# A change to a kernel

A Trainium2 kernel in Tile for eight cores. Each change is traced through the code before it is run; then its result is given, and at the end why.

## The inputs

From the reference program:

~~~python
kernel_name = 'mk_macaron_d1_jaxref_r4_6ff480'
_drawn_inputs = setup_float32
def setup_float32(seed: int=0):
    np.random.seed(seed)
    _w = jnp.asarray
    def _L0_attn_setup():
        import jax, jax.numpy as jnp
        import numpy as np
        B, L, D_INNER, D_STATE, DT_RANK = (4, 256, 512, 16, 128)
        key = jax.random.key(0)
        ks = jax.random.split(key, 4)
        x = jax.random.normal(ks[0], (B, L, D_INNER), dtype=jnp.float32)
        W_x = jax.random.normal(ks[1], (DT_RANK + 2 * D_STATE, D_INNER), dtype=jnp.float32) * 0.02
        W_dt = jax.random.uniform(ks[2], (D_INNER, DT_RANK), dtype=jnp.float32, minval=-0.1, maxval=0.1)
        b_dt = jax.random.normal(ks[3], (D_INNER,), dtype=jnp.float32) * 0.02
        A_log = jnp.log(jnp.tile(jnp.arange(1, D_STATE + 1, dtype=jnp.float32)[None, :], (D_INNER, 1)))
        D_param = jnp.ones((D_INNER,), dtype=jnp.float32)
        return {'x': x, 'W_x': W_x, 'W_dt': W_dt, 'b_dt': b_dt, 'A_log': A_log, 'D_param': D_param}
    _L0_attn_in = _L0_attn_setup()
    def _L0_ffn_setup():
        import jax, jax.numpy as jnp
        import numpy as np
        EPS = 1e-08
        def _quantize(w):
            gamma = jnp.mean(jnp.abs(w))
            return jnp.clip(jnp.round(w / (gamma + EPS)), -1.0, 1.0)
        def _bitlinear(x, w):
            return jnp.matmul(x, _quantize(w).T)
        key = jax.random.key(0)
        k1, k2, k3, k4 = jax.random.split(key, 4)
        d, h = (512, 1408)
        x = jax.random.normal(k1, (4, 512, d), dtype=jnp.float32)
        w1 = jax.random.normal(k2, (h, d), dtype=jnp.float32)
        w2 = jax.random.normal(k3, (h, d), dtype=jnp.float32)
        w3 = jax.random.normal(k4, (d, h), dtype=jnp.float32)
        return {'x': x, 'w1': w1, 'w2': w2, 'w3': w3}
    _L0_ffn_in = _L0_ffn_setup()
    _d = {'L0_attn_x': _L0_attn_in['x'], 'L0_attn_W_x': _L0_attn_in['W_x'], 'L0_attn_W_dt': _L0_attn_in['W_dt'], 'L0_attn_b_dt': _L0_attn_in['b_dt'], 'L0_attn_A_log': _L0_attn_in['A_log'], 'L0_attn_D_param': _L0_attn_in['D_param'], 'L0_ffn_w1': _L0_ffn_in['w1'], 'L0_ffn_w2': _L0_ffn_in['w2'], 'L0_ffn_w3': _L0_ffn_in['w3']}
    _x0 = _d['L0_attn_x']
    _d['L0_attn_x'] = jax.random.normal(jax.random.fold_in(jax.random.key(0), 1), (1, 2048, 512), dtype=_x0.dtype)
    del _x0
    return _d
def setup_float32(seed=0):
    import zlib
    import numpy as np
    out = dict(_drawn_inputs(seed))
    spreads = {'L0_attn_D_param': (1.0, 0.6)}
    factors = {'L0_attn_W_x': 8.0, 'L0_attn_W_dt': 8.0, 'L0_attn_b_dt': 34.483, 'L0_attn_A_log': 8.0}
    for name, (base, spread) in spreads.items():
        noise = np.random.default_rng([zlib.crc32(name.encode()), seed]).standard_normal(out[name].shape)
        drawn = base * np.exp(spread * noise) if base else spread * noise
        out[name] = jnp.asarray(drawn.astype(out[name].dtype))
    for name, factor in factors.items():
        out[name] = (out[name] * factor).astype(out[name].dtype)
    return out
def setup_inputs():
    return {k: jnp.asarray(v).astype(jnp.bfloat16) for k, v in setup_float32(0).items()}
~~~

## The kernel

This version passes the check below.

~~~python
from concourse import mybir
from concourse import bass
A = mybir.ActivationFunctionType
O = mybir.AluOpType
F = mybir.dt.float32
B = mybir.dt.bfloat16
AX = mybir.AxisListType
E = mybir.EngineType
GROUPS = [list(range(8))]
ALL = ("core_a", "core_b", "hbm")
L, D, NS, R, H = 2048, 512, 16, 128, 1408
CS = [128, 128]
NT = sum(CS)
KH = H // 128
PEJ = 3
LN_EPS = 1e-5
Q_EPS = 1e-8
def input_shard_spec():
    return {
        "L0_ffn_w1": (ALL, None),
        "L0_ffn_w2": (ALL, None),
        "L0_ffn_w3": (ALL, None),
        "L0_attn_A_log": (ALL, None),
    }
def kernel(tc, ins, outs):
    nc = tc.nc
    V, S, P, T, SP = nc.vector, nc.scalar, nc.gpsimd, nc.tensor, nc.sync
    x, out = ins["L0_attn_x"], outs[0]
    base = [sum(CS[:c]) for c in range(len(CS))]
    with (
        tc.sbuf_pool(name="const", bufs=1) as cp,
        tc.sbuf_pool(name="work", bufs=2) as wp,
        tc.psum_pool(name="ps", bufs=2) as pp,
    ):
        def bank(name):
            return pp.tile([128, 512], F, name=name, tag="tp")
        def mmbank(name):
            return pp.tile([128, 512], F, name=name, tag="mm")
        def wide(name):
            return pp.tile([128, 1024], F, name=name, tag="bc")
        ms = tc.manual_schedule(engines={E.PE, E.DVE, E.Activation, E.Pool})
        ms.__enter__()
        setup = tc.sbuf_pool(name="setup", bufs=1)
        sp = setup.__enter__()
        w12 = sp.tile([88, 2, 2, D], B, name="w12")
        w3 = sp.tile([64, H], B, name="w3")
        w3s = sp.tile([128, H // 2], B, name="w3s")
        SP.dma_start(out=w12[:, 0], in_=ins["L0_ffn_w1"][:, :].rearrange("(q j) d -> j q d", q=2))
        S.dma_start(out=w12[:, 1], in_=ins["L0_ffn_w2"][:, :].rearrange("(q j) d -> j q d", q=2))
        SP.dma_start(out=w3s[:], in_=ins["L0_ffn_w3"][:, :].rearrange("d (i f) -> (d i) f", i=2))
        SP.dma_start(out=w3[:], in_=ins["L0_ffn_w3"][:, :])
        S.preload_act_table(A.Exp)
        pid = SP.partition_id()
        xt = []
        for c, n in enumerate(CS):
            t = cp.tile([128, D], B, name=f"xt{c}")
            SP.dma_start(out=t[0:n], in_=x[0, bass.ds(pid * n + 8 * base[c], n), :])
            xt.append(t)
        wx = sp.tile([128, D], B, name="wx")
        wx2 = sp.tile([32, D], B, name="wx2")
        SP.dma_start(out=wx[:], in_=ins["L0_attn_W_x"][0:128, :])
        SP.dma_start(out=wx2[:], in_=ins["L0_attn_W_x"][128:160, :])
        wdt = sp.tile([128, 4, 128], B, name="wdt")
        SP.dma_start(out=wdt[:], in_=ins["L0_attn_W_dt"][:, :].rearrange("(k p) r -> p k r", p=128))
        bdt = cp.tile([1, D], B, name="bdt")
        SP.dma_start(out=bdt[:], in_=ins["L0_attn_b_dt"][None, :])
        dpar = sp.tile([1, D], B, name="dpar")
        SP.dma_start(out=dpar[:], in_=ins["L0_attn_D_param"][None, :])
        al = sp.tile([128, 8], B, name="al")
        SP.dma_start(out=al[:], in_=ins["L0_attn_A_log"][:, :].rearrange("(j d) n -> (d n) j", j=8))
        acc = cp.tile([128, 4], F, name="acc")
        V.memset(acc[:], 0.0)
        one = cp.tile([128, 128], B, name="one")
        onef = sp.tile([128, 128], F, name="onef")
        V.memset(one[:], 1.0)
        V.memset(onef[:], 1.0)
        ident = cp.tile([128, 128], B, name="ident")
        nident = sp.tile([128, 128], B, name="nident")
        hident = sp.tile([128, 128], B, name="hident")
        P.affine_select(out=ident[:], in_=one[:], compare_op=O.is_equal, fill=0.0, base=0,
                        pattern=[[-1, 128]], channel_multiplier=1)
        V.tensor_scalar(nident[:], ident[:], -1.0, None, O.mult)
        V.tensor_scalar(hident[:], ident[:], 0.5, None, O.mult)
        mhalf = cp.tile([128, 1], F, name="mhalf")
        P.memset(mhalf[:], -0.5)
        wsrc = cp.tile([128, 512], B, name="wsrc")
        V.memset(wsrc[:], 1.0)
        n_warm = [0]
        def warm(times):
            n_warm[0] += 1
            ps = mmbank(f"warm{n_warm[0]}")
            for _ in range(times):
                T.matmul(ps[:], one[:], wsrc[:], start=True, stop=True)
        warm(7)
        V.tensor_reduce(acc[0:88, 0:1], w12[:, 0].rearrange("j q d -> j (q d)"), op=O.add, axis=AX.X,
                        apply_absolute_value=True)
        junk = sp.tile([88, 2 * D], B, name="junk")
        junk3 = sp.tile([128, H // 4], B, name="junk3")
        S.activation(junk[:], w12[:, 1].rearrange("j q d -> j (q d)"), A.Abs, accum_out=acc[0:88, 1:2])
        V.tensor_reduce(acc[:, 2:3], w3s[:, 0:352], op=O.add, axis=AX.X, apply_absolute_value=True)
        S.activation(junk3[:], w3s[:, 352:704], A.Abs, accum_out=acc[:, 3:4])
        accg = cp.tile([128, 8, 4], F, name="accg")
        with tc.collective(replica_groups=GROUPS, shared_outs=[accg[:]], sems=1) as cc:
            (recv,) = cc.sems
            inc = cc.remote_dma_broadcast_einops(accg[:], acc[:], remote_sem=recv, repeat="R p f -> S p R f")
            cc.wait_inc(recv, inc, acquire=[accg[:]])
        def norm_stats(src_ap, n, name):
            st = wp.tile([128, 6], F, name=name + "st", tag="lnst", bufs=3)
            mv = wp.tile([128, 2], F, name=name + "mv", tag="lnmv", bufs=4)
            V.bn_stats(st[0:n], src_ap)
            V.bn_aggr(mv[0:n], st[0:n])
            ve = wp.tile([128, 1], F, name=name + "ve", tag="lnve", bufs=4)
            V.tensor_scalar(ve[0:n], mv[0:n, 1:2], LN_EPS, None, O.add)
            rs = wp.tile([128, 1], F, name=name + "rs", tag="lnrs", bufs=4)
            P.tensor_tensor(rs[0:n], ve[0:n], mhalf[0:n], O.pow)
            return mv, rs
        def norm_apply(src_ap, mv, rs, n, name):
            xn = wp.tile([128, D], B, name=name + "xn", tag="lnxn")
            V.tensor_scalar(xn[0:n], src_ap, mv[0:n, 0:1], rs[0:n], O.subtract, O.mult)
            return xn
        acct = cp.tile([128, 4], F, name="acct")
        V.tensor_reduce(acct[:], accg[:].rearrange("p r f -> p f r"), op=O.add, axis=AX.X)
        psg = bank("ps_g")
        T.matmul(psg[:, 0:4], onef[:], acct[:], start=True, stop=False)
        T.matmul(psg[:, 2:3], onef[:], acct[:, 3:4], start=False, stop=True)
        thr = cp.tile([128, 3], F, name="thr")
        nthr = cp.tile([128, 3], F, name="nthr")
        up = cp.tile([128, 2], F, name="up")
        V.tensor_scalar(thr[:], psg[:, 0:3], 0.5 / (H * D), 0.5 * Q_EPS, O.mult, O.add)
        V.tensor_scalar(up[:, 0:1], thr[:, 1:2], 1.0 + 2.0 ** -23, None, O.mult)
        V.tensor_scalar(up[:, 1:2], thr[:, 1:2], -1.0 - 2.0 ** -23, None, O.mult)
        V.tensor_scalar(nthr[:], thr[:], -1.0, None, O.mult)
        mp = sp.tile([88, 2, 2, D], B, name="mp")
        mn = sp.tile([88, 2, 2, D], B, name="mn")
        mp3 = sp.tile([64, H], B, name="mp3")
        mn3 = sp.tile([64, H], B, name="mn3")
        WT = cp.tile([128, 8, 2, 8, 88], B, name="WT")
        W3T = cp.tile([128, KH, 8, 64], B, name="W3T")
        src = [[sp.tile([128, 4, 88], B, name=f"src{q}{w}") for w in range(2)] for q in range(2)]
        src3 = sp.tile([128, KH, 64], B, name="src3")
        w3v = w3[:].rearrange("d (r q j) -> d q r j", r=8, q=2)
        wps = [wide(f"ps_w{q}") for q in range(2)]
        def quant(w, q):
            if w == 0:
                V.tensor_scalar(mp[:, 0, q], w12[:, 0, q], thr[0:88, 0:1], None, O.is_gt)
                V.tensor_scalar(mn[:, 0, q], w12[:, 0, q], nthr[0:88, 0:1], None, O.is_lt)
            else:
                S.activation(mp[:, 1, q], w12[:, 1, q], A.Sign, bias=up[0:88, 1:2])
                S.activation(mn[:, 1, q], w12[:, 1, q], A.Sign, bias=up[0:88, 0:1])
        def turn(w, q):
            pv = wps[q][:].rearrange("p (k j) -> p k j", j=128)
            ia, ib = ((ident, nident), (hident, hident))[w]
            for dk in range(4):
                o = pv[:, w * 4 + dk, 0:88]
                sl = slice(dk * 128, (dk + 1) * 128)
                T.matmul(o, mp[:, w, q, sl], ia[0:88, 0:88], start=True, stop=False)
                T.matmul(o, mn[:, w, q, sl], ib[0:88, 0:88], start=False, stop=True)
            if w == 0:
                V.tensor_copy(src[q][w][:], pv[:, 0:4, 0:88])
            else:
                S.activation(src[q][w][:], pv[:, 4:8, 0:88], A.Copy)
        def quant3(q):
            sl = slice(q * 704, (q + 1) * 704)
            V.tensor_scalar(mp3[:, sl].rearrange("d (r j) -> d r j", r=8), w3v[:, q], thr[0:64, 2:3], None, O.is_gt)
            V.tensor_scalar(mn3[:, sl].rearrange("d (r j) -> d r j", r=8), w3v[:, q], nthr[0:64, 2:3], None, O.is_lt)
        def transposed(xn, n, name):
            ps = bank(name + "psT")
            pv = ps[:].rearrange("p (k t) -> p k t", k=4)[:, :, 0:n]
            for k in range(4):
                T.matmul(pv[:, k], xn[0:n, k * 128:(k + 1) * 128], ident[0:n, 0:n], start=True, stop=True)
            xT = wp.tile([128, 4, 128], B, name=name + "T", tag="xT", bufs=len(CS) + 1)
            S.activation(xT[:, :, 0:n], pv, A.Copy)
            return xT
        wbc = cp.tile([128, 4, 2, 8, 16], B, name="wbc")
        wdtT = sp.tile([128, D], B, name="wdtT")
        wc = cp.tile([128, 4, D], B, name="wc")
        a0 = cp.tile([128, 8], F, name="a0")
        aneg = cp.tile([128, 8], F, name="aneg")
        Dbc = cp.tile([128, D], F, name="Dbc")
        ones_w = sp.tile([128, 64, 16], B, name="ones_w")
        seldt = cp.tile([128, PEJ * 8, 16], B, name="seldt")
        seldx = cp.tile([128, PEJ * 8, 16], B, name="seldx")
        seldt_f = seldt[:].rearrange("p a b -> p (a b)")
        seldx_f = seldx[:].rearrange("p a b -> p (a b)")
        sums = cp.tile([128, 8], B, name="sums")
        tmps = sp.tile([128, 8], B, name="tmps")
        state = cp.tile([128, 8], F, name="state")
        def small():
            ps = bank("ps_wx2")
            for k in range(4):
                T.matmul(ps[:, k * 32:(k + 1) * 32], wx2[:, k * 128:(k + 1) * 128], ident[0:32, 0:32], start=True, stop=True)
            pv = ps[:, 0:128].rearrange("p (k b n) -> p k b n", k=4, b=2)
            S.activation(wbc[:, :, :, 0], pv, A.Copy)
            for i in range(1, 8):
                P.tensor_copy(wbc[:, :, :, i], wbc[:, :, :, 0])
            yield
            ps = bank("ps_wdt")
            for k in range(4):
                T.matmul(ps[:, k * 128:(k + 1) * 128], wdt[:, k], ident[:], start=True, stop=True)
            S.activation(wdtT[:], ps[:], A.Copy)
            for k in range(4):
                yield
                ps = bank(f"ps_wc{k}")
                T.matmul(ps[:], wx[:, k * 128:(k + 1) * 128], wdtT[:], start=True, stop=True)
                if k % 2:
                    S.activation(wc[:, k], ps[:], A.Copy)
                else:
                    V.tensor_copy(wc[:, k], ps[:])
            yield
            S.activation(a0[:], al[:], A.Exp)
            V.tensor_scalar(aneg[:], a0[:], -1.0, None, O.mult)
            ps = bank("ps_D")
            T.matmul(ps[:], one[0:1, :], dpar[:], start=True, stop=True)
            S.activation(Dbc[:], ps[:], A.Copy)
            P.memset(ones_w[:], 1.0)
            P.affine_select(out=seldt[:], in_=ones_w[:, 0:PEJ * 8], compare_op=O.is_equal, fill=0.0, base=0,
                            pattern=[[-1, PEJ * 8], [0, 16]], channel_multiplier=1)
            P.affine_select(out=seldx[:], in_=ones_w[:, 0:PEJ * 8], compare_op=O.is_equal, fill=0.0, base=-64,
                            pattern=[[-1, PEJ * 8], [0, 16]], channel_multiplier=1)
            P.affine_select(out=tmps[:], in_=one[:, 0:8], compare_op=O.is_ge, fill=0.0, base=0,
                            pattern=[[-16, 8]], channel_multiplier=1)
            P.affine_select(out=sums[:], in_=tmps[:], compare_op=O.is_ge, fill=0.0, base=15,
                            pattern=[[16, 8]], channel_multiplier=-1)
            yield
        with tc.collective(replica_groups=GROUPS, shared_outs=[WT[:], W3T[:]], sems=6) as cc:
            def send(q, w):
                sem = cc.sems[2 * q + w]
                dst = WT[:, w * 4:w * 4 + 4, q]
                inc = cc.remote_dma_broadcast_einops(dst, src[q][w][:], remote_sem=sem, repeat="R p k f -> S p k R f")
                cc.wait_inc(sem, inc, acquire=[dst])
            def send3(i, a, b):
                inc = cc.remote_dma_broadcast_einops(W3T[:, a:b], src3[:, a:b], remote_sem=cc.sems[4 + i],
                                                     repeat="R p k f -> S p k R f")
                cc.wait_inc(cc.sems[4 + i], inc, acquire=[W3T[:, a:b]])
            quant(0, 0)
            quant(1, 0)
            turn(0, 0)
            send(0, 0)
            quant(0, 1)
            turn(1, 0)
            send(0, 1)
            turn(0, 1)
            send(1, 0)
            l1 = [norm_stats(xt[0][0:CS[0]], CS[0], "l10")]
            quant(1, 1)
            warm(2)
            turn(1, 1)
            send(1, 1)
            xn = norm_apply(xt[0][0:CS[0]], *l1[0], CS[0], "l10")
            x1T = [transposed(xn, CS[0], "l10")]
            quant3(0)
            quant3(1)
            small_steps = small()
            next(small_steps)
            next(small_steps)
            ps = wide("ps_w3")
            pv = ps[:, 0:704].rearrange("p (k j) -> p k j", j=64)
            for k in range(KH):
                sl = slice(k * 128, (k + 1) * 128)
                T.matmul(pv[:, k], mp3[:, sl], ident[0:64, 0:64], start=True, stop=False)
                T.matmul(pv[:, k], mn3[:, sl], nident[0:64, 0:64], start=False, stop=True)
            S.activation(src3[:, 0:6], pv[:, 0:6], A.Copy)
            send3(0, 0, 6)
            V.tensor_copy(src3[:, 6:11], pv[:, 6:11])
            send3(1, 6, 11)
            for c in range(1, len(CS)):
                l1.append(norm_stats(xt[c][0:CS[c]], CS[c], f"l1{c}"))
        WTf = WT[:].rearrange("p k q r j -> p k (q r j)")
        W3Tf = W3T[:].rearrange("p k r d -> p k (r d)")
        class Ffn:
            def __init__(self, xT, c, name, groups):
                self.xT, self.n, self.name, self.groups = xT, CS[c], name, groups
                self.per = 256 // self.n
                self.st, self.todo, self.done, self.po = {}, [], 0, None
            def mm(self, g, bank_of=mmbank):
                n, per, kk = self.n, self.per, self.groups[g]
                ps = bank_of(f"{self.name}p{g}")
                pv = ps[:, 0:512].rearrange("p (w f) -> p w f", w=2)[:, :, 0:per * n].rearrange("p w (i t) -> p w i t", i=per)
                for i, k in enumerate(kk):
                    for w in range(2):
                        for dk in range(4):
                            T.matmul(pv[:, w, i], WTf[:, w * 4 + dk, k * 128:(k + 1) * 128], self.xT[:, dk, 0:n],
                                     start=(dk == 0), stop=(dk == 3))
                self.st[g] = pv
            def act(self, g):
                n, kk, pv = self.n, self.groups[g], self.st[g]
                th = wp.tile([128, 256], F, name=f"{self.name}th{g}", tag="th", bufs=3)
                thv = th[:, 0:len(kk) * n].rearrange("p (i t) -> p i t", t=n)
                S.activation(thv, pv[:, 0, 0:len(kk)], A.Tanh, scale=0.5)
                self.st[g] = (pv, thv)
            def hd(self, g):
                n, kk = self.n, self.groups[g]
                pv, thv = self.st.pop(g)
                h = wp.tile([128, 256], B, name=f"{self.name}hd{g}", tag="hd", bufs=14)
                hv = h[:, 0:len(kk) * n].rearrange("p (i t) -> p i t", t=n)
                V.scalar_tensor_tensor(hv, thv, 1.0, pv[:, 1, 0:len(kk)], O.add, O.mult)
                self.todo += [(k, hv[:, i]) for i, k in enumerate(kk)]
            def project(self, keep=0):
                if self.po is None:
                    self.po = bank(self.name + "o")
                while len(self.todo) > keep:
                    k, hk = self.todo.pop(0)
                    T.matmul(self.po[0:self.n], hk, W3Tf[:, k], start=(self.done == 0), stop=(self.done == KH - 1))
                    self.done += 1
            def steps(self, proj, first=0):
                G = len(self.groups)
                for g in range(first, G + 2):
                    if g < G:
                        self.mm(g)
                        self.act(g)
                    if proj and self.todo:
                        self.project()
                    if 1 <= g <= G and g - 1 in self.st:
                        self.hd(g - 1)
                    yield
        def groups_of(c):
            per = 256 // CS[c]
            return [list(range(g, min(g + per, KH))) for g in range(0, KH, per)]
        first = [[0, 1], [2, 3], [4], [5, 6], [7, 8], [9, 10]] if CS[0] > 85 else groups_of(0)
        f1 = [Ffn(x1T[0], 0, "f10", first)]
        for g in range(3):
            f1[0].mm(g)
            f1[0].act(g)
            if g:
                f1[0].hd(g - 1)
        for k in range(3):
            next(small_steps)
        f1[0].hd(2)
        for _ in small_steps:
            pass
        for c in range(1, len(CS)):
            n = CS[c]
            xn = norm_apply(xt[c][0:n], *l1[c], n, f"l1{c}")
            x1T.append(transposed(xn, n, f"l1{c}"))
            f1.append(Ffn(x1T[c], c, f"f1{c}", groups_of(c)))
        for g in range(3, len(first)):
            f1[0].mm(g)
            f1[0].act(g)
            if g > 3:
                f1[0].hd(g - 1)
        f1[0].hd(len(first) - 1)
        setup.__exit__(None, None, None)
        deep = tc.sbuf_pool(name="deep", bufs=3, reuse_waits="tile")
        dp = deep.__enter__()
        fronts, skips = {}, {}
        def skip(c):
            n = CS[c]
            xd, u, x1 = skips[c]
            P.tensor_tensor(xd[0:n], u[0:n], Dbc[0:n], O.mult)
            P.tensor_tensor(xd[0:n], xd[0:n], x1[0:n], O.add)
        def front(c, fast=False):
            n = CS[c]
            if fast:
                f1[c].project()
                S.preload_act_table(A.Softplus)
                yield
            po = f1[c].po
            x1 = cp.tile([128, D], F, name=f"x1{c}")
            V.scalar_tensor_tensor(x1[0:n], po[0:n], 0.25, xt[c][0:n], O.mult, O.add)
            yield
            mv, rs = norm_stats(x1[0:n], n, f"l2{c}")
            yield
            u = wp.tile([128, D], B, name=f"u{c}", tag="u")
            V.tensor_scalar(u[0:n], x1[0:n], mv[0:n, 0:1], rs[0:n], O.subtract, O.mult)
            yield
            uT = transposed(u, n, f"l2{c}")
            yield
            pdt = bank(f"psdt{c}")
            for dk in range(4):
                T.matmul(pdt[0:n], uT[:, dk, 0:n], wc[:, dk], start=(dk == 0), stop=False)
            T.matmul(pdt[0:n], one[0:1, 0:n], bdt[:], start=False, stop=True)
            pb = bank(f"psbc{c}")
            pv = pb[:, 0:256].rearrange("p (b t) -> p b t", b=2)[:, :, 0:n]
            for b in range(2):
                for dk in range(4):
                    T.matmul(pv[:, b], wbc[:, dk, b].rearrange("p i n -> p (i n)"), uT[:, dk, 0:n],
                             start=(dk == 0), stop=(dk == 3))
            yield
            dd = wp.tile([128, 8, 2, 64], B, name=f"dd{c}", tag="dd")
            if not fast:
                S.preload_act_table(A.Softplus)
            S.activation(dd[0:n, :, 0], pdt[0:n].rearrange("p (s d) -> p s d", s=8), A.Softplus)
            S.preload_act_table(A.Exp)
            bc = wp.tile([128, 2, n], B, name=f"bc{c}", tag=f"bcsrc{c}", bufs=1)
            if fast:
                V.tensor_copy(bc[:], pv)
            else:
                S.activation(bc[:], pv, A.Copy)
            bcg = cp.tile([128, 2, 8, n], B, name=f"bcg{c}")
            dg = cp.tile([128, 8, n], B, name=f"dg{c}")
            with tc.collective(replica_groups=GROUPS, shared_outs=[bcg[:], dg[:]], sems=2) as cc:
                inc = cc.remote_dma_broadcast_einops(bcg[:], bc[:], remote_sem=cc.sems[0], repeat="R p b t -> S p b R t")
                cc.wait_inc(cc.sems[0], inc, acquire=[bcg[:]])
                yield
                V.tensor_tensor(dd[0:n, :, 1], dd[0:n, :, 0], u[0:n].rearrange("p (s d) -> p s d", s=8), O.mult)
                yield
                ds = wp.tile([128, 8, n], B, name=f"ds{c}", tag=f"ds{c}", bufs=1)
                for h in range(2):
                    pw = bank(f"psdd{c}{h}")
                    pwv = pw[:].rearrange("p (s t) -> p s t", s=4)[:, :, 0:n]
                    for s in range(4):
                        T.matmul(pwv[:, s], dd[0:n, h * 4 + s].rearrange("p a b -> p (a b)"), ident[0:n, 0:n],
                                 start=True, stop=True)
                    if fast and h == 0:
                        V.tensor_copy(ds[:, 0:4], pwv)
                    else:
                        S.activation(ds[:, h * 4:h * 4 + 4], pwv, A.Copy)
                yield
                inc = cc.remote_dma_broadcast_einops(dg[:], ds[:], remote_sem=cc.sems[1], rearrange="R p S t -> S p R t")
                cc.wait_inc(cc.sems[1], inc, acquire=[dg[:]])
            xd = cp.tile([128, D], F, name=f"xd{c}")
            skips[c] = (xd, u, x1)
            dd_ = nc.dram_tensor(f"dgd{c}", [128, 8, n], B)
            SP.dma_start(out=dd_[:], in_=dg[:])
            fronts[c] = (xd, bcg, dg, dd_[:].rearrange("(k c) r t -> k c (r t)", k=2))
            yield
        def flat(ap):
            return ap.rearrange("p r t -> p (r t)")
        live, reps, dx1 = {}, {}, []
        def by_pe(c, j):
            return c == 0 and j < PEJ
        def fetch(c, j):
            if by_pe(c, j):
                return
            m = 8 * CS[c]
            rep = dp.tile([128, 2, m], B, name=f"rep{c}{j}", tag="rep")
            for k in range(2):
                SP.dma_start(out=rep[:, k], in_=fronts[c][3][k, 8 * j:8 * j + 8].unsqueeze(1).to_broadcast([8, 16, m]))
            reps[c, j] = rep
        def pre(c, j, late=False):
            n = CS[c]
            m = 8 * n
            _, bcg, dg, _ = fronts[c]
            da = dp.tile([128, m], F, name=f"da{c}{j}", tag="da")
            db = dp.tile([128, m], B, name=f"db{c}{j}", tag="db")
            if by_pe(c, j):
                sl = slice(j * 128, (j + 1) * 128)
                px = wide(f"px{c}{j}")
                pd = wide(f"pd{c}{j}")
                halves = lambda t: t[:].rearrange("p (i t) -> p i t", i=2)[:, :, 0:m // 2]
                hv = lambda ap: ap.rearrange("p (i t) -> p i t", i=2)
                for i in range(2):
                    T.matmul(halves(px)[:, i], seldx_f[:, sl], flat(dg[:])[:, i * m // 2:(i + 1) * m // 2], start=True, stop=True)
                for i in range(2):
                    T.matmul(halves(pd)[:, i], seldt_f[:, sl], flat(dg[:])[:, i * m // 2:(i + 1) * m // 2], start=True, stop=True)
                if j == 0:
                    V.tensor_tensor(hv(db[:]), halves(px), hv(flat(bcg[:, 0])), O.mult)
                    S.activation(hv(da[:]), halves(pd), A.Exp, scale=aneg[:, j:j + 1])
                else:
                    dx = dp.tile([128, m], B, name=f"dx{c}{j}", tag="dx", bufs=2)
                    S.activation(hv(dx[:]), halves(px), A.Copy)
                    if late:
                        dx1.append((db, dx, bcg))
                    else:
                        P.tensor_tensor(db[:], dx[:], flat(bcg[:, 0]), O.mult)
                    S.activation(hv(da[:]), halves(pd), A.Exp, scale=aneg[:, j:j + 1])
            else:
                rep = reps.pop((c, j))
                S.activation(da[:], rep[:, 0], A.Exp, scale=aneg[:, j:j + 1])
                P.tensor_tensor(db[:], rep[:, 1], flat(bcg[:, 0]), O.mult)
            live[c, j] = (da, db)
        def scan(c, j):
            m = 8 * CS[c]
            da, db = live[c, j]
            h = dp.tile([128, m], B, name=f"h{c}{j}", tag="h")
            V.tensor_tensor_scan(h[:], da[:], db[:], 0.0 if c == 0 else state[:, j:j + 1], O.mult, O.add)
            live[c, j] = h
        def weigh(c, j):
            m = 8 * CS[c]
            h = live[c, j]
            z = dp.tile([128, m], B, name=f"z{c}{j}", tag="z")
            V.tensor_tensor(z[:], h[:], flat(fronts[c][1][:, 1]), O.mult)
            if c + 1 < len(CS):
                S.activation(state[:, j:j + 1], h[:, m - 1:m], A.Copy)
            live[c, j] = z
        pys = {}
        def reduce_n(c, j):
            n = CS[c]
            if j == 0:
                pys[c] = bank(f"py{c}")
            pyv = pys[c][:].rearrange("p (r d) -> p r d", r=8)
            z = live.pop((c, j))
            for r in range(8):
                T.matmul(pyv[0:n, r, j * 8:(j + 1) * 8], z[:, r * n:(r + 1) * n], sums[:], start=True, stop=True)
        def back(c, tail=False):
            n = CS[c]
            ys = wp.tile([128, 8, 64], B, name=f"ys{c}", tag="ys")
            S.activation(ys[0:n], pys[c][0:n].rearrange("p (r d) -> p r d", r=8), A.Copy)
            yg = wp.tile([128, 8, 64], B, name=f"yg{c}", tag="yg")
            with tc.collective(replica_groups=GROUPS, shared_outs=[yg[0:n]], sems=1) as cc:
                inc = cc.remote_dma_broadcast_einops(yg[0:n], ys[0:n], remote_sem=cc.sems[0], rearrange="R p S d -> S p R d")
                cc.wait_inc(cc.sems[0], inc, acquire=[yg[0:n]])
            if tail:
                warm(14)
            yield
            yield
            yield
            x2 = cp.tile([128, D], F, name=f"x2{c}")
            V.tensor_tensor(x2[0:n], yg[0:n].rearrange("p r d -> p (r d)"), fronts[c][0][0:n], O.add)
            yield
            mv, rs = norm_stats(x2[0:n], n, f"l3{c}")
            yield
            xn = norm_apply(x2[0:n], mv, rs, n, f"l3{c}")
            yield
            xT = transposed(xn, n, f"l3{c}")
            yield
            o = Ffn(xT, c, f"f2{c}", groups_of(c))
            yield from o.steps(True)
            fin = wp.tile([128, D], B, name=f"fin{c}", tag="fin")
            V.scalar_tensor_tensor(fin[0:n], o.po[0:n], 0.25, x2[0:n], O.mult, O.add)
            fg = wp.tile([128, 8, D], B, name=f"fg{c}", tag="fg")
            with tc.collective(replica_groups=GROUPS, shared_outs=[fg[0:n]], sems=1) as cc:
                inc = cc.remote_dma_broadcast_einops(fg[0:n], fin[0:n], remote_sem=cc.sems[0], repeat="R p d -> S p R d")
                cc.wait_inc(cc.sems[0], inc, acquire=[fg[0:n]])
            SP.dma_start(out=out[0, 8 * base[c]:8 * (base[c] + n), :].rearrange("(r p) d -> p r d", p=n), in_=fg[0:n])
        def run(gen):
            for _ in gen:
                pass
        stage = front(0, fast=True)
        nx = f1[1]
        G1 = len(nx.groups)
        next(stage)
        nx.mm(0)
        next(stage)
        next(stage)
        nx.mm(1)
        next(stage)
        next(stage)
        next(stage)
        nx.mm(2, wide)
        next(stage)
        nx.act(0)
        next(stage)
        nx.hd(0)
        next(stage)
        nx.act(1)
        nx.hd(1)
        nx.mm(3, wide)
        nx.act(2)
        nx.hd(2)
        nx.mm(4)
        nx.act(3)
        nx.mm(5)
        next(stage)
        nx.hd(3)
        nx.act(4)
        nx.hd(4)
        nx.act(5)
        nx.hd(5)
        def ahead():
            for c in range(1, len(CS)):
                if c > 1:
                    yield from f1[c].steps(False)
                    f1[c].project()
                    yield
                yield from front(c)
        order = [(c, j) for c in range(len(CS)) for j in range(8)]
        todo = [ahead()]
        def bg(times):
            for _ in range(times):
                for g in todo:
                    next(g, None)
        def need(i):
            if i < len(order) and order[i][0] not in fronts:
                while order[i][0] not in fronts:
                    next(todo[0])
        for k in range(PEJ, PEJ + 1):
            fetch(*order[k])
        pre(*order[0])
        pre(*order[1], late=True)
        nx.project()
        for i, (c, j) in enumerate(order):
            need(i + 3)
            if i + 3 < len(order):
                fetch(*order[i + 3])
            if i + 2 < len(order):
                pre(*order[i + 2])
            scan(c, j)
            if i == 0:
                db, dx, bcg = dx1.pop()
                V.tensor_tensor(db[:], dx[:], flat(bcg[:, 0]), O.mult)
            if c and j == 1:
                skip(c - 1)
            if i == len(order) - 2:
                skip(c)
            if i:
                bg(1)
                weigh(*order[i - 1])
                bg(1)
                reduce_n(*order[i - 1])
                if order[i - 1][1] == 7:
                    todo.append(back(order[i - 1][0]))
                bg(1)
        weigh(*order[-1])
        reduce_n(*order[-1])
        for g in todo:
            run(g)
        run(back(len(CS) - 1, tail=True))
        deep.__exit__(None, None, None)
        ms.__exit__(None, None, None)
~~~

## The check

Each version is built for the chip and then run in the instruction-level simulator with its race detector on. The run must end, and the outputs must be finite and agree with the reference within bounds. A version can fail by a data race, a semaphore race, a deadlock, NaN or inf, wrong values, a read of memory that it has not written, or a refusal by the build. The simulator fills memory that was never written with NaN and refuses most reads of bytes that still belong to an earlier tile. Tile gives a tile its slot at its first write; tiles of one tag take their slots in the order in which the code first writes them, while other ready work may be reordered; a deadlock over slots is found when the kernel is built.

## Change 1, to the kernel above

~~~diff
--- before.py
+++ after.py
@@ -9,7 +9,7 @@
 GROUPS = [list(range(8))]
 ALL = ("core_a", "core_b", "hbm")
 L, D, NS, R, H = 2048, 512, 16, 128, 1408
-CS = [128, 128]
+CS = [128, 96, 32]
 NT = sum(CS)
 KH = H // 128
 PEJ = 3
~~~

### Trace

1. The diff has one hunk: `CS = [128, 128]` becomes `[128, 96, 32]`. It alters `base` (0, 128, 224), the `n` of every chunk after the first, `len(CS)`, the set of group lists, the length of `order` (24), the `xT` count (4), and a third tile in per-chunk tags such as `u`, `dd`, `lnxn`, `ys`, `fin`. It also adds a third front and back in the tags `tp` and `mm`.

2. Rows: `pid * n + 8 * base[c]` gives pid·128, 1024 + pid·96 and 1792 + pid·32. The last core ends at 1792 + 224 + 32 = 2048. The output ranges match, so nothing overlaps.

3. FFN shapes: `256 // n` gives 2, 2 and 8. Chunk 1 gets six groups, so the hard-coded `nx.mm(0)`..`nx.mm(5)` covers k = 0..10. Chunk 2 gets [0..7] and [8..10]. The largest `th`/`hd` use is 8·32 = 256 columns, the tile width. One w half is 256 fp32, and both fill one 2 KiB bank.

4. When does the third front run? `front(1)` takes nexts 1 to 9 of `ahead()`. `f1[2].steps(False)` takes 10 to 13 (G + 2 = 4), `project` takes 14, and `front(2)` takes 15 to 23. With three `bg(1)` per trip from i = 1, nexts 16 to 18 fall at i = 6 and next 23 at i = 8. `fronts[2]` therefore exists well before `need(16)` at i = 13.

5. Does PSUM tag `tp` starve? From i = 1, `pys[0]` holds one slot of two. The others pass through the second in turn: `po`, transpose, `pdt`, `pb`, `psdd`. `pb` waits for the Softplus that reads `pdt`, and Softplus does not need `pb`, so no cycle forms. `front(2)` ends at i = 8, just as `back(0)` starts. `back(0)` takes 16 nexts and ends at i = 13, before `back(1)` starts at i = 16. At most `pys` and one other tile are live; closed.

6. `hd` has 14 slots for 6 + 6 + 2 first-FFN tiles, and chunk 0's are already projected. `x1T` holds three of four `xT` slots. `l20T` takes the fourth, and later transposes reuse slots whose matmuls precede them.

7. Tag `u`: `u = wp.tile([128, D], B, name=f"u{c}", tag="u")` names no bufs, so it has the pool's two. `u0` and `u1` fill them. `u2` is first written by `V.tensor_scalar(u[0:n], ...)` at next 17, in trip i = 6. Has `u0` been released by then?

8. The last reader of `u0` is not in `front(0)`. `skips[c] = (xd, u, x1)` keeps it for `P.tensor_tensor(xd[0:n], u[0:n], Dbc[0:n], O.mult)`, called by `if c and j == 1: skip(c - 1)`. `order[9]` is (1,1), so `skip(0)` is issued on Pool at i = 9. The DVE write of `u2` at i = 6 must wait for that Pool read.

9. Can Pool reach `skip(0)` while DVE stands at `u2`? Inside `tc.manual_schedule(engines={E.PE, E.DVE, E.Activation, E.Pool})` the two engines are taken in code order. Before `skip(0)`, Pool has the `db` products of `pre(*order[8])` at i = 6 through `pre(*order[11])` at i = 9. `db` comes from `dp` with bufs=3, so `db` of `order[11]` needs the slot of `order[8]`. That slot is released by `scan(1,0)` at i = 8.

10. `scan(1,0)` is a DVE `tensor_tensor_scan`, behind the `u2` write of i = 6. The loop is: `u2` (DVE) waits for `skip(0)` (Pool), behind the `db` product of `order[11]` (Pool), which waits for `scan(1,0)` (DVE), behind `u2`. Only two chunks existed before, so no third `u` was written.

11. Could an earlier release save it? `skip(0)` has only the one call site, at i = 9, so the reader cannot be dropped. If Pool work were freely reordered, `skip(0)` would have its inputs early and could run. The manual schedule over Pool speaks against that.

12. Remaining places: `dd`, `lnxn`, `ys`, `yg` have readers ahead of the third writer. `state` is written by `weigh(1, j)` after `scan(1, j)` reads it and before `scan(2, j)`. The added SBUF is a few row-wide tiles: `xt2`, `x1`, `xd`, `x2` and one `xT`.

13. Forecast: the slot cycle through `u` and `db` arises on every run of this engine order, and it is met while the kernel is being built. The arithmetic would otherwise be sound, so a deadlock is expected. The remaining doubt is how strictly the manual schedule holds Pool to code order.

Verdict before the run: it deadlocks (chance of passing: 8 in 100).

### Result

The version deadlocked.

~~~text
concourse.bass_interp.DeadlockException: Deadlock detected!
Tile u2_1058 (needed by I-1059, InstTensorScalarPtr from kernel.py::364) is waiting for a slot of tag 'u' of pool 'work' (bufs=2); all of that tag's slots are held by u0_570, u1_792.
Tile rep14_1167 (needed by I-1168, InstDMACopy from kernel.py::428) is waiting for a slot of tag 'rep' of pool 'deep' (bufs=3); all of that tag's slots are held by rep11_1038, rep12_1075, rep13_1123.
If the tiles on a line above must be live at the same time, raise bufs= for their tag or give some of them another tag.
Core 0, ins I-1069, InstMatmult from kernel.py::170 deadlocked waiting for instruction I-1059, InstTensorScalarPtr from kernel.py::364 to complete in instruction I-1069
Core 0, ins I-1070, InstMatmult from kernel.py::170 deadlocked waiting for instruction I-1059, InstTensorScalarPtr from kernel.py::364 to complete in instruction I-1070
Core 0, ins I-1070, InstMatmult from kernel.py::170 deadlocked waiting for instruction I-1069, InstMatmult from kernel.py::170 to start in instruction I-1070
Core 0, ins I-1071, InstMatmult from kernel.py::170 deadlocked waiting for instruction I-1070, InstMatmult from kernel.py::170 to start in instruction I-1071
Core 0, ins I-1072, InstMatmult from kernel.py::170 deadlocked waiting for instructi
~~~

## Trying a fix

Steps 7 to 10 found it: `u2_1058` waits on tag `u` (bufs=2), held by `u0_570` and `u1_792`. `rep14` likely follows, since its slot needs a later `pre`. Three `u` slots break the cycle without moving `skip`. The message is cut after I-1071.

~~~diff
--- before.py
+++ after.py
@@ -361,5 +361,5 @@
             mv, rs = norm_stats(x1[0:n], n, f"l2{c}")
             yield
-            u = wp.tile([128, D], B, name=f"u{c}", tag="u")
+            u = wp.tile([128, D], B, name=f"u{c}", tag="u", bufs=len(CS))
             V.tensor_scalar(u[0:n], x1[0:n], mv[0:n, 0:1], rs[0:n], O.subtract, O.mult)
             yield
~~~

Each of the three chunks gets its own `u` slot, so the DVE write of `u2` no longer waits for `skip(0)`. The cost is 1 KiB per partition on an estimated 175 KiB, within the usable 208. Remaining risks are a hidden fault in the 96-row and 32-row remote sends, or in the third use of tags such as `yg` and `fg`. Their readers precede the reuse, so a pass is likely. Chance of passing: 84 in 100.

The patched version passed the check.

The run confirms that with a third `u` slot the build no longer deadlocks and the three-chunk split passes with its values, though the patched version was not run on a chip. The patch cures the fault, keeps the whole change and adds no ordering. It gives up 1 KiB per partition. The total of 175 KiB remains an estimate, and the reading of `rep14` is an inference that the run did not test alone.

## Why change 1 failed

The rule that decides the case comes from the code: `manual_schedule` lists DVE and Pool, so each keeps code order, as the stop bears out. If a new tile can get no other slot of its tag, and the last reader of the one it needs stands on its own queue behind work that waits for something placed after the new tile's first write on that write's engine, and both engines keep code order, the slot is never freed.

Pool meets this before the product of step 10. The product of `order[10]` (i = 8) needs the `db` slot of `order[7]`, freed by `scan(0,7)` at i = 7, which stands behind `u2` on DVE. The message prints no waiting `db` tile, so this link is read from the code alone, and Pool may stop earlier still.

Before the change two chunks made only two `u` tiles, and the two slots held them.

On a chip. The build stops while the instructions are being ordered, so no program exists and nothing reaches a chip.

The trace in hindsight. The forecast of a deadlock was right. Steps 7 to 10 decided it, and their counts hold on recount: 9 yields, then 4 and 1, put `u2` at next 17, and trip 6 covers nexts 16 to 18.

Step 1 is wrong on one tag: `lnxn` takes two tiles per chunk and goes from four to six, so its third tile is not new. Step 10 closes its loop at `order[11]`; by the same count Pool is blocked at least one product earlier.

The doubt in steps 11 and 13 about Pool's order is settled by the stop: `skip(0)` did not run ahead. The trace did not foresee the `rep` line, which likely follows from the stalled Activation queue. It named no second fault, and the patched version, which passed, showed none.

To carry over. When a change adds a chunk to a kernel with manually ordered engines, count each fixed-`bufs` tag's tiles, find the last reader of the tile whose slot the new one needs, and check whether that reader's queue waits on work behind the new write.
